# A change to a kernel

A Trainium2 kernel in Tile. Each change is traced through the code before it is run; then its result is given, and at the end why.

## The inputs

From the reference program:

~~~python
kernel_name = 'mk_gnn_preln_d1_gnn_r8_3a1a56'
_drawn_inputs = setup_inputs
def setup_inputs(seed: int=0):
    np.random.seed(seed)
    _w = jnp.asarray
    def _rec_inputs():
        import jax
        import jax.numpy as jnp
        _gk = jax.random.key(seed)
        x = -0.0009044 + 1 * jax.random.normal(jax.random.fold_in(_gk, 1), (12500, 32), jnp.float32)
        src = jax.random.randint(jax.random.fold_in(_gk, 2), (400000,), 0, 12500, jnp.int32)
        dst = jax.random.randint(jax.random.fold_in(_gk, 3), (400000,), 0, 12500, jnp.int32)
        _o = jnp.argsort(dst, stable=True)
        src = src[_o]
        dst = dst[_o]
        edge_attr_32 = 0.000196303 + 1.00016 * jax.random.normal(jax.random.fold_in(_gk, 11), (400000, 32), jnp.float32)
        return (x, src, dst, edge_attr_32)
    x, src, dst, edge_attr_32 = _rec_inputs()
    def _L0_gnn_setup():
        import jax, jax.numpy as jnp
        import numpy as np
        N_NODES = 6250
        N_EDGES = 100000
        X_DIM = 32
        E_DIM = 32
        HID = 64
        OUT = 32
        key = jax.random.key(seed)
        ks = jax.random.split(key, 6)
        x = jax.random.normal(ks[0], (N_NODES, X_DIM), dtype=jnp.float32)
        edge_index = jax.random.randint(ks[1], (2, N_EDGES), 0, N_NODES, dtype=jnp.int64)
        edge_attr = jax.random.normal(ks[2], (N_EDGES, E_DIM), dtype=jnp.float32)
        in_dim = 2 * X_DIM + E_DIM
        W1 = jax.random.normal(ks[3], (in_dim, HID), dtype=jnp.float32) * (1.0 / np.sqrt(in_dim))
        b1 = jnp.zeros((HID,), dtype=jnp.float32)
        W2 = jax.random.normal(ks[4], (HID, OUT), dtype=jnp.float32) * (1.0 / np.sqrt(HID))
        b2 = jnp.zeros((OUT,), dtype=jnp.float32)
        return {'x': x, 'edge_index': edge_index, 'edge_attr': edge_attr, 'W1': W1, 'b1': b1, 'W2': W2, 'b2': b2}
    _L0_gnn_all = _L0_gnn_setup()
    _L0_gnn_in = {k: v for k, v in _L0_gnn_all.items() if k in ('W1', 'b1', 'W2', 'b2')}
    del _L0_gnn_all
    return {'x': x, 'src': src, 'dst': dst, 'edge_attr_32': edge_attr_32, 'L0_gnn_W1': _L0_gnn_in['W1'], 'L0_gnn_b1': _L0_gnn_in['b1'], 'L0_gnn_W2': _L0_gnn_in['W2'], 'L0_gnn_b2': _L0_gnn_in['b2']}
def setup_inputs(seed=0):
    import zlib
    import numpy as np
    out = dict(_drawn_inputs(seed))
    spreads = {'L0_gnn_b1': (0.0, 0.1), 'L0_gnn_b2': (0.0, 0.1)}
    factors = {}
    for name, (base, spread) in spreads.items():
        noise = np.random.default_rng([zlib.crc32(name.encode()), seed]).standard_normal(out[name].shape)
        drawn = base * np.exp(spread * noise) if base else spread * noise
        out[name] = jnp.asarray(drawn.astype(out[name].dtype))
    for name, factor in factors.items():
        out[name] = (out[name] * factor).astype(out[name].dtype)
    return out
~~~

## The kernel

This version passes the check below. Parts that the changes do not touch are left out, as marked.

~~~python
from contextlib import ExitStack
import concourse.bass as bass
import concourse.tile as tile
from concourse import mybir
from concourse.masks import make_identity
from concourse._compat import with_exitstack
F32 = mybir.dt.float32
F32R = mybir.dt.float32r
F16 = mybir.dt.float16
BF16 = mybir.dt.bfloat16
I32 = mybir.dt.int32
AF = mybir.ActivationFunctionType
ALU = mybir.AluOpType
AX = mybir.AxisListType
DRAM = bass.MemoryType.DRAM
PSUM = bass.MemoryType.PSUM
SP = mybir.EngineType.SP
PE = mybir.EngineType.PE
DVE = mybir.EngineType.DVE
ACT = mybir.EngineType.Activation
POOL = mybir.EngineType.Pool
P = 128
N = 12500
E = 400000
D = 32
HID = 64
NT = 98
NP = P * NT
NS = 4
W = 32
ROWS = 24
SHIFT = 8
C = 512
J = C // P
K = C // D
HALF = K // 2
NCH = 196
S = NCH * C
SE = E // NS
TS = S // P
EP = NS * S
KEYS = 4
LOAD = 4
A1 = 7
A0 = NT // A1
MM = 4
MMC = range(2, NCH - 2)
MMX = [17 + 2 * (k * 83 // 34) for k in range(34)]
TILES = len(MMC) * MM
PLACES = TILES + len(MMX)
SLOTS = 48
PAD = 16
PAD_HOT = 24
PAD_ZERO = 32
SOME = 3
AHEAD = 4
BLOCK = 14
NB = NCH // BLOCK
FIRST = 16
LATE = NCH - 8
PIECE = 2 * A0
GP = 3
HELD = {0: (3, 'b1'), 2: (3, 'b2'), 4: (3, 'b3'), 6: (3, 'n0'), 8: (2, 'ht'), 10: (2, 'a1'), 12: (2, 'tr'), 14: (2, 'a2'), 16: (2, 'l2'), 18: (2, 'a3'), 20: (2, 'lv'), 22: (2, 'b0')}
SOON = {(3, 0): 'a0', (3, 6): 'a2', (4, 0): 'a3', (4, 6): 'b0', (5, 0): 'b1', (5, 6): 'b2'}
ROUND = 12582912.0
LOW = 1e30
BY_ACT = range(A1 - 3, A1)
BY_ACT_LATE = range(A1 - 5, A1)
ZERO = 392
WEIGHTS = 6 * HID + D + 2
EPS = 1e-5
def ap(t, offset, dims):
    return bass.AP(tensor=t.tensor, offset=t.offset + offset, ap=dims)
@with_exitstack
def gnn_kernel(ctx, tc, x, src, src_mm, src_x, src_t, dst, dst_ext, lo, lo_c, ends_b, edge_attr, weights, w1, w2, b2, out):
    nc = tc.nc
    const = ctx.enter_context(tc.tile_pool(name="const", bufs=1))
    dram = ctx.enter_context(tc.tile_pool(name="dram", bufs=1, space=DRAM))
    gathered = ctx.enter_context(tc.tile_pool(name="gathered", bufs=14))
    h_d = dram.tile([NP, D], F32, name="h_d")
    q_d = dram.tile([NP, HID], F32, name="q_d")
    pen_d = dram.tile([EP], BF16, name="pen_d")
    top_d = dram.tile([NP, D], F32, name="top_d")
    key_d = dram.tile([(TILES + len(MMX)) * P], F16, name="key_d")
    acc_d = dram.tile([NP, D], F32, name="acc_d")
    v_d = dram.tile([P, D], F32, name="v_d")
    src_i = const.tile([P, NCH, K], I32, name="src_i")
    nc.sync.dma_start(src_i[:, :MMC.start].rearrange("p c t -> p (c t)"), src[:, :MMC.start * K])
    xs = const.tile([P, NT, D], F32, name="xs")
    x_rows = x
    x_v = x.rearrange("(p t) f -> p t f", p=P)
    h_v = h_d.rearrange("(p t) f -> p t f", p=P)
    pieces = [slice(k, min(k + PIECE, NT)) for k in range(0, NT, PIECE)]
    nc.scalar.dma_start(xs[:, pieces[GP]], x_v[:, pieces[GP]])
    for k in range(GP):
        (nc.sync, nc.scalar)[k % 2].dma_start(xs[:, pieces[k]], x_v[:, pieces[k]])
    nc.sync.dma_start(src_i[:, MMC.start:].rearrange("p c t -> p (c t)"), src[:, MMC.start * K:])
    lo_i = const.tile([1, NCH, NS], I32, name="lo_i")
    nc.sync.dma_start(lo_i, lo_c.rearrange("(o c) s -> o c s", o=1))
    ident = const.tile([P, P], F32, name="ident")
    make_identity(nc, ident)
    counts = const.tile([P, W + A1 + A0], F32, name="counts")
    nc.gpsimd.iota(counts[:, :W], pattern=[[1, W]], base=1, channel_multiplier=0,
                   allow_small_or_imprecise_dtypes=True)
    nc.gpsimd.iota(counts[:, W:W + A1], pattern=[[1, A1]], base=0, channel_multiplier=A1,
                   allow_small_or_imprecise_dtypes=True)
    nc.gpsimd.iota(counts[:, W + A1:], pattern=[[1, A0]], base=0, channel_multiplier=0,
                   allow_small_or_imprecise_dtypes=True)
    below = const.tile([P, NCH // 2, 2], F32, name="below")
    key_n = const.tile([P, A1], F32, name="key_n")
    nc.gpsimd.iota(key_n, pattern=[[-1, A1]], base=0, channel_multiplier=-A1,
                   allow_small_or_imprecise_dtypes=True)
    hs = const.tile([P, 2, A1, D, A0], F32R, name="hs")
    start = const.tile([P, 2], F32, name="start")
    for s in range(NS):
        nc.gpsimd.iota(start[s * W:(s + 1) * W], pattern=[[-SHIFT, 2]], base=0, channel_multiplier=-1,
                       allow_small_or_imprecise_dtypes=True)
    place_k = const.tile([P, TILES + SLOTS], F32, name="place_k")[:, :PLACES]
    src_xi = const.tile([P, SLOTS], I32, name="src_xi")[:, :len(MMX)]
    nc.sync.dma_start(src_xi, src_x)
    wt = const.tile([P, WEIGHTS], F32, name="wt")
    nc.scalar.dma_start(wt, weights)
    wq = wt[:, 0:4 * HID]
    w1a = wt[:, 4 * HID:5 * HID]
    w1c = wt[:, 5 * HID:6 * HID]
    w2x = wt[:, 6 * HID:6 * HID + D]
    b2c = wt[:, WEIGHTS - 2:WEIGHTS - 1]
    b1c = wt[:, WEIGHTS - 1:WEIGHTS]
    ones_p = const.tile([P, P], F32, name="ones")
    nc.vector.memset(ones_p, 1.0)
    ones = ones_p[:, :1]
    lane = const.tile([P, 1], F32, name="lane")
    nc.gpsimd.iota(lane, pattern=[[0, 1]], base=0, channel_multiplier=1, allow_small_or_imprecise_dtypes=True)
    sound = const.tile([P, 1], F32, name="sound")
    eps = const.tile([P, 1], F32, name="eps")
    nc.vector.memset(eps, EPS)
    bad = const.tile([P, NB + 5, 2], F32, name="bad")
    nc.vector.memset(bad[:, NB:], 0.0)
    general_i = const.tile([1, 1], I32, name="general_i")
    late_lo = const.tile([P, NCH - 1 - LATE], F32, name="late_lo")
    def gather(c):
        n = min(K - MM * (c in MMC), (SE - c * C) // D) - (c in MMX)
        parts = []
        for k in range(0, n, SOME):
            parts.append(gathered.tile([P, SOME, D], F32, name="gh"))
            for i in range(min(SOME, n - k)):
                ins = nc.gpsimd.indirect_dma_start(
                    out=parts[-1][:, i, :], out_offset=None, in_=h_d[:, :],
                    in_offset=bass.IndirectOffsetOnAxis(ap=src_i[:, c, k + i:k + i + 1], axis=0))
                hold(c, k + i, ins)
        return parts
    if PAD:
        const.tile([P, PAD], F32, name="pad")
    early = ctx.enter_context(tc.tile_pool(name="early", bufs=2))
    raws = []
    def raw_gather(i):
        raws.append(early.tile([P, HALF, D], F32, name="xg", bufs=3))
        for k in range(HALF):
            nc.gpsimd.indirect_dma_start(
                out=raws[i][:, k, :], out_offset=None, in_=x[:, :],
                in_offset=bass.IndirectOffsetOnAxis(ap=src_i[:, i // 2, i % 2 * HALF + k:i % 2 * HALF + k + 1],
                                                    axis=0))
    for i in range(3):
        raw_gather(i)
    early_ps = ctx.enter_context(tc.tile_pool(name="early_ps", bufs=1, space=PSUM))
    ctx.enter_context(tc.manual_schedule(engines={SP, PE, DVE, ACT, POOL}))
    consts = early_ps.tile([P, C], F32, name="consts")[:, :W + A1 + A0]
# ... lines 168 to 175 left out
    def passes(iteration, name, ins):
        passed[iteration, name] = ins
    def hold(c, i, ins):
        at = HELD.get(i + c % 2 * (K - MM))
        if at and c // 2 - at[0] >= 0:
            waiting.append((ins, (c // 2 - at[0], at[1])))
        if (c, i) in SOON:
            waiting.append((ins, (0, SOON[c, i])))
    waiting = []
    hts = {}
    loaded_b, ats = {}, {}
    def group(out, of, last=None):
        nc.vector.tensor_scalar(out, of, 1.0 / A0, 0.5 / A0 - 0.5, op0=ALU.mult, op1=ALU.add)
        nc.vector.tensor_scalar(out, out, ROUND, None, op0=ALU.add)
        nc.vector.tensor_scalar(out if last is None else last, out, ROUND, None, op0=ALU.subtract)
    def places(start, stop):
        se = src_i[:, MMC.start + start:MMC.start + stop, K - MM:]
        pk = place_k[:, :len(MMC) * MM].rearrange("p (c m) -> p c m", m=MM)[:, start:stop]
        group(pk, se)
        nc.vector.scalar_tensor_tensor(pk, pk, -float(A0), se, op0=ALU.mult, op1=ALU.add)
    extras = {}
    def places_x():
        pk = place_k[:, TILES:]
        group(pk, src_xi)
        nc.vector.scalar_tensor_tensor(pk, pk, -float(A0), src_xi, op0=ALU.mult, op1=ALU.add)
    def load_key_x(c):
        if c in MMX:
            small = early.tile([P, P // 2 + A0], F32, name="kx", bufs=2)
            key = small[:, :P // 2].bitcast(F16)
            nc.scalar.dma_start(key, ap(key_d, (TILES + MMX.index(c)) * P, [[0, P], [1, P]]))
            extras[c] = key, small[:, P // 2:], []
    def one_hot_x(c):
        if c in MMX:
            key, mask, spaces = extras[c]
            for k in range(0, A1, 2):
                if k:
                    spaces.append(early.tile([P, HALF, D], F32R, name="xg", bufs=3).rearrange("p k d -> p (k d)"))
                else:
                    spaces.append(early.tile([P, ZERO], F32R, name="zero", bufs=1)[:, :2 * P])
# ... lines 215 to 220 left out
    def load_keys(c, queue=nc.scalar):
        if c in MMC and (c - MMC.start) % KEYS == 0:
            n = min(KEYS, MMC.stop - c)
            kb = early.tile([P, KEYS, MM * P], F16, name="kb", bufs=2)
            queue.dma_start(kb[:, :n], ap(key_d, (c - MMC.start) * MM * P,
                                           [[0, P], [MM * P, n], [1, MM * P]]))
            for k in range(n):
                keys[c + k] = kb[:, k]
    def hot_of(c):
        if PAD_HOT and not hots:
            early.tile([P, PAD_HOT], F32, name="pad_hot", bufs=1)
        if c not in hots:
            hots[c] = early.tile([P, A1, MM * P], F32R, name="hot", bufs=2)
        return hots[c]
    def one_hots(c, start, stop):
        if c not in MMC:
            return
        n = stop - start
        if n == 0:
            return
        nc.vector.tensor_tensor(hot_of(c)[:, start:stop], keys[c][:, None, :].to_broadcast([P, n, MM * P]),
                                key_ps[:, start:stop, None].to_broadcast([P, n, MM * P]), op=ALU.is_equal)
    def by_act(c):
        return BY_ACT_LATE if c >= NCH - 5 else BY_ACT
    def one_hots_act(c):
        if c not in MMC:
            return
        for k in by_act(c):
            away = early.tile([P, MM * P], F32, name="away", bufs=2)
            nc.scalar.activation(away, keys[c], AF.Square, bias=key_n[:, k:k + 1])
            nc.scalar.activation(hot_of(c)[:, k], away, AF.Relu, bias=ones, scale=-1.0)
    def mask_of(c):
        if c in MMC:
            masks[c] = early.tile([P, MM, A0], F32, name="mask", bufs=2)
            nc.vector.tensor_tensor(
                masks[c], place_ps[:, None, :].to_broadcast([P, MM, A0]),
                place_k[:, (c - MMC.start) * MM:(c - MMC.start + 1) * MM, None].to_broadcast([P, MM, A0]),
                op=ALU.is_equal)
    def tile(c, m):
        if c not in MMC or m == MM and c not in MMX:
            return
        if m == 0:
            mm_rows[c] = early.tile([P, MM, D], F32, name="gm", bufs=4)
        if m < MM:
            hot = [hots[c][:, k, m * P:(m + 1) * P] for k in range(A1)]
            mask, row = masks[c][:, m], mm_rows[c][:, m]
        else:
            _, mask, spaces = extras.pop(c)
            hot = [spaces[k // 2][:, k % 2 * P:(k % 2 + 1) * P] for k in range(A1)]
            row = gh[c][-1][:, SOME - 1]
        po = early_ps.tile([P, C], F32, name="pv", bufs=3)[:, :D * A0]
        for k in range(A1):
            for part in range(2):
                ins = nc.tensor.matmul(po, hot[k], hs[:, part, k].rearrange("p f a -> p (f a)"),
                                 start=(k == 0 and part == 0), stop=(k == A1 - 1 and part == 1))
        if m == 0 and c % 2 == 0:
            passes(c // 2 - 2, "n0", ins)
        passes(c // 2 - 1, "ab"[c % 2] + str(m), ins)
        of_group = po.rearrange("p (f a) -> p f a", a=A0)
        one = early.tile([P, D, A0], F32, name="one", bufs=2)
        nc.vector.tensor_tensor(one, of_group, mask[:, None, :].to_broadcast([P, D, A0]), op=ALU.mult)
        nc.vector.tensor_reduce(row, one, axis=AX.X, op=ALU.max)
    turned = set()
    def to_features(c, part):
# ... lines 285 to 287 left out
        if c not in hts:
            hts[c] = early.tile([P, K, D], F32, name="ht", bufs=4)
# ... lines 290 to 306 left out
    def load_block(b, queue=nc.scalar):
        edges = early.tile([P, 2, NS * BLOCK, J], I32, name="di")
        queue.dma_start(edges, dst[:, b])
        ends = early.tile([P, 2, NS * BLOCK], I32, name="ends")
        queue.dma_start(ends, ap(ends_b, b * 2 * NS * BLOCK, [[0, P], [NS * BLOCK, 2], [1, NS * BLOCK]]))
        loaded_b[b] = edges[:, 0], edges[:, 1], ends[:, 0], ends[:, 1]
    def make_block(b):
        di, dn, lo_b, hi_b = loaded_b.pop(b)
        at = ats[b] = early.tile([P, NS * BLOCK, J], F32, name="at")
        step = early.tile([P, NS * BLOCK, J], F32, name="step", bufs=1)
        wide = early.tile([P, NS * BLOCK], F32, name="wide", bufs=1)
        nc.vector.tensor_tensor(at, di, lo_b[:, :, None].to_broadcast([P, NS * BLOCK, J]), op=ALU.subtract)
        nc.vector.tensor_tensor(step, di, dn, op=ALU.is_gt)
        nc.vector.tensor_reduce(bad[:, b, 0:1], step, axis=AX.XY, op=ALU.max)
        nc.vector.tensor_tensor(step, di, dn, op=ALU.not_equal)
        nc.vector.scalar_tensor_tensor(at, at, 1.0, step, op0=ALU.add, op1=ALU.mult)
        nc.vector.tensor_tensor(wide, hi_b, lo_b, op=ALU.subtract)
        nc.vector.tensor_reduce(bad[:, b, 1:2], wide, axis=AX.X, op=ALU.max)
    with tc.tile_pool(name="nodes", bufs=1) as pool, tc.tile_pool(name="nodes_ps", bufs=2, space=PSUM) as ps:
        sp = pool.tile([P, TILES + len(MMX)], I32, name="sp")
        nc.scalar.dma_start(sp, src_mm)
        load_block(0, nc.sync)
        if PAD_ZERO:
            early.tile([P, PAD_ZERO], F32, name="pad_zero", bufs=1)
        zero = early.tile([P, ZERO], F32, name="zero", bufs=1)
        nc.vector.memset(zero, 0.0)
        h = pool.tile([P, NT, D], F32, name="h")
        sq = pool.tile([P, NT, D], F32, name="sq")
        lo_w = pool.tile([P, NCH], I32, name="lo_w")
        nc.scalar.dma_start(lo_w, ap(lo, 0, [[NCH, NS], [0, W], [1, NCH]]))
        shares = [(pool.tile([P, 2, PIECE], F32, name=f"st{k}"), r) for k, r in enumerate(pieces)]
        def total(out, of):
            nc.vector.tensor_reduce(out, of, axis=AX.X, op=ALU.add)
        def norm_1(st, sq, h, of):
            n = of.shape[1]
            total(st[:, 0, :n], of)
            nc.vector.scalar_tensor_tensor(h, st[:, 0, :n, None].to_broadcast([P, n, D]), -1.0 / D, of,
                                           op0=ALU.mult, op1=ALU.add)
            nc.scalar.activation(sq, h, AF.Square)
        def norm_2(st, sq):
            n = sq.shape[1]
            total(st[:, 1, :n], sq)
            nc.scalar.activation(st[:, 0, :n], st[:, 1, :n], AF.Sqrt, scale=1.0 / D, bias=eps)
        def norm_3(st, h):
            n = h.shape[1]
            nc.vector.reciprocal(st[:, 1, :n], st[:, 0, :n])
            nc.vector.scalar_tensor_tensor(h, h, 0.0, st[:, 1, :n, None].to_broadcast([P, n, D]),
                                           op0=ALU.max, op1=ALU.mult)
        raw_st, raw_sq = {}, {}
        def raw_1(i):
            raw_st[i] = early.tile([P, 2, HALF], F32, name="xt", bufs=2)
            if i // 2 not in hts:
                hts[i // 2] = early.tile([P, K, D], F32, name="ht", bufs=4)
            raw_sq[i] = hts[i // 2][:, i % 2 * HALF:(i % 2 + 1) * HALF]
            norm_1(raw_st[i], raw_sq[i], raws[i], raws[i])
        def raw_2(i):
            norm_2(raw_st[i], raw_sq[i])
        def raw_3(i):
            norm_3(raw_st[i], raws[i])
            nc.vector.transpose(raw_sq[i].rearrange("p k e -> p (k e)"),
                                raws[i].rearrange("p k f -> p (k f)"))
# ... lines 368 to 379 left out
        def q_transpose(i):
            fours = steps[i]
            rows = fours[0][1] * D
            hp = ps.tile([P, 4, P], F32, name="hp")
            for j, (k, n) in enumerate(fours):
                nc.tensor.transpose(hp[:n * D, j], h[:, k:k + n].rearrange("p t f -> p (t f)"), ident)
            hts_q.append(pool.tile([P, 4, P], F32, name="hq", bufs=2))
            nc.vector.tensor_copy(hts_q[i][:rows, :len(fours)], hp[:rows, :len(fours)])
        def q_multiply(i):
            fours = steps[i]
            qs = pool.tile([P, 16, HID], F32, name="qs", bufs=4)
            for j in range(0, len(fours), 2):
                two = fours[j:j + 2]
                pp = ps.tile([P, 8, HID], F32, name="pp", bufs=2)
                for m, (k, n) in enumerate(two):
                    nc.tensor.matmul(pp[:, 4 * m:4 * m + n].rearrange("p t o -> p (t o)"), hts_q[i][:n * D, j + m],
                                     wq[:n * D, :n * HID], start=True, stop=True)
                k, n = two[0][0] - fours[0][0], sum(n for _, n in two)
                nc.scalar.activation(qs[:, k:k + n], pp[:, :n], AF.Copy)
            k, n = fours[0][0], sum(n for _, n in fours)
            nc.sync.dma_start(q_v[:, k:k + n], qs[:, :n])
        def parts_of(k):
            r = pieces[k]
            g = slice(r.start // A0, r.stop // A0)
            return [h[:, r].rearrange("p (g a) f -> p g a f", a=A0)] + \
                [hs[:, part, g].rearrange("p g f a -> p g a f") for part in range(2)]
        def split_1(k):
            hr, h1, _ = parts_of(k)
            nc.scalar.activation(h1, hr, AF.Copy)
        def split_2(k):
            hr, h1, h2 = parts_of(k)
            nc.vector.tensor_tensor(h2, hr, h1, op=ALU.subtract)
        for k in range(2):
            split_1(k)
            q_transpose(k)
        key = pool.tile([P, TILES + len(MMX)], F32, name="key")
        key16 = pool.tile([P, TILES + len(MMX)], F16, name="key16")
        group(key, sp, key16)
        nc.sync.dma_start(key_d.rearrange("(p e) -> p e", p=P), key16)
        load_keys(MMC.start, nc.sync)
        de = pool.tile([P, EP // P + 1], I32, name="de")
        nc.sync.dma_start(de, ap(dst_ext, 0, [[EP // P, P], [1, EP // P + 1]]))
        for i in range(len(steps)):
            q_multiply(i)
            if i + 2 < len(steps):
                q_transpose(i + 2)
            if i < 5:
                (raw_2, raw_3, raw_1)[i % 3](i // 3 + i % 3 // 2)
            if i == 1:
                raw_gather(3)
            if i < len(pieces):
                split_2(i)
                if i + 2 < len(pieces):
                    split_1(i + 2)
        one_hots(2, 0, BY_ACT.start)
        one_hots_act(2)
        raw_1(2)
        places(0, FIRST)
        mask_of(2)
        raw_2(2)
        raw_3(2)
        nc.vector.tensor_tensor(late_lo, start[:, 0:1].to_broadcast([P, NCH - 1 - LATE]), lo_w[:, LATE:NCH - 1],
                                op=ALU.subtract)
        nc.vector.tensor_tensor(below, start[:, None, :].to_broadcast([P, NCH // 2, 2]), lo_w.rearrange("p (c x) -> p c x", x=2)[:, :, 0:1]
                                .to_broadcast([P, NCH // 2, 2]), op=ALU.subtract)
        pen = pool.tile([P, EP // P], BF16, name="pen")
        for k in range(0, EP // P, EP // P // 4):
            r = slice(k, k + EP // P // 4)
            nc.vector.tensor_tensor(pen[:, r], de[:, k + 1:k + 1 + EP // P // 4], de[:, r], op=ALU.not_equal)
            nc.scalar.activation(pen[:, r], pen[:, r], AF.Copy, scale=-LOW)
        nc.sync.dma_start(pen_d.rearrange("(p e) -> p e", p=P), pen)
    ea_v = edge_attr.rearrange("s f e -> (s f) e")
    with tc.tile_pool(name="edges", bufs=3) as pool, tc.tile_pool(name="edges_ps", bufs=1, space=PSUM) as ps:
        loaded = {}
        wide = {}
        windows = {}
        ofs = {}
        bases = {}
        banks = {}
        fetched = {}
        late_x = {}
        old = src_i[:, MMC.start:LATE - 4].rearrange("p c t -> p (c t)").bitcast(F32)
        late = {}
        edges = {}
        q_two = ap(q_d, 0, [[HID, NP - SHIFT], [SHIFT * HID, 2], [1, HID]])
        def load_edges(c):
            if c < NCH:
                n = min(LOAD, NCH - c) * C
                edges[c] = pool.tile([P, LOAD * C], F32, name="ea", bufs=2)
                nc.sync.dma_start(edges[c][:, :n], ea_v[:, c * C:c * C + n])
        def load_wide(t, of, c, n, queue):
            if c:
                queue.dma_start(t[:, :n], ap(of[0], of[1] + c * C, [[S, NS], [0, D], [1, n]]))
            else:
                for s in range(NS):
                    queue.dma_start(t[s * D:(s + 1) * D, :n], ap(of[0], of[1] + s * S, [[0, D], [1, n]]))
        def load(c, queue=nc.scalar):
            if c % LOAD == 0:
                n = min(LOAD, NCH - c) * C
                if c not in edges:
                    load_edges(c)
                ea = edges.pop(c)
                db = pool.tile([P, LOAD * C], I32, name="db", bufs=2)
                pb = pool.tile([P, LOAD * C], BF16, name="pb", bufs=2)
                if c:
                    load_wide(db, (dst_ext, 1), c, n, queue)
                    load_wide(pb, (pen_d, 0), c, n, queue)
                wide[c] = db, pb
                for k in range(c, min(c + LOAD, NCH)):
                    loaded[k] = [t[:, (k - c) * C:(k - c + 1) * C] for t in (ea, db, pb)]
            if c % 2 == 0:
                _, base = nc.values_load_multi_w_load_instructions(
                    lo_i[0:1, c:c + 2], engines=[SP], min_val=0, max_val=N,
                    skip_runtime_bounds_check_because="dst is a node, or N where the host pads")
                for k in range(2):
                    bases[c + k] = base[k * NS:(k + 1) * NS]
                fetched[c // 2] = pool.tile([P, 2, HID], F32, name="qf", bufs=3)
                for s in range(NS):
                    nc.sync.dma_start(fetched[c // 2][s * W:(s + 1) * W], q_two[bass.ds(bases[c][s], W)])
            windows[c] = bases.pop(c)
        def late_load(c, x, k):
            if c not in late_x:
                at = 2 * (NT - 64) * D + (c - LATE) // 2 * 4 * D
                late_x[c] = old[:, at:at + 4 * D].rearrange("p (i x f) -> p i x f", i=2, x=2)
            for i, t in enumerate((x_rows, h_d)[:1 + (c < NCH - 2)]):
                nc.sync.dma_start(late_x[c][k * W:(k + 1) * W, i, x, :], t[bass.ds(windows[c + x][k], W), :])
        def late_loads(c):
            for x in range(1 + (c < NCH - 2)):
                for k in range(NS):
                    late_load(c, x, k)
        def window_hots(c):
            if c < NCH - 2:
                of = ofs[c] = pool.tile([P, C], F32, name="of", bufs=2)
            else:
                if c == NCH - 2:
                    last_of.append(early.tile([P, KEYS, MM * P], F16, name="kb", bufs=2))
                of = ofs[c] = last_of[0][:, c % 2 * 2:c % 2 * 2 + 2].rearrange("p k e -> p (k e)").bitcast(F32)
            nc.scalar.activation(of, loaded[c][1], AF.Square, bias=below[:, c // 2, c % 2:c % 2 + 1])
            nc.scalar.activation(of, of, AF.Relu, bias=ones, scale=-1.0)
        last_of = []
        def lasts(c, last=None):
            if last is None:
                last = pool.tile([P, J, NS, W], F32R, name="last", bufs=2)
            at = ats[c // BLOCK].rearrange("p (s c) j -> p s c j", s=NS)[:, :, c % BLOCK].rearrange("p s j -> p j s")
            nc.vector.tensor_tensor(last, count_ps[:, None, None, :].to_broadcast([P, J, NS, W]),
                                    at[:, :, :, None].to_broadcast([P, J, NS, W]), op=ALU.is_equal)
            return last
        def blocks(c):
            return min(J, -(-(SE - c * C) // P))
        def add_b2(c, sm):
            n = blocks(c) * P
            sb = pool.tile([P, C], F32, name="sb", bufs=2)
            nc.scalar.activation(sb[:, :n], sm[:, :n], AF.Identity, bias=b2c)
            return sb
        def leave_1(c, sb):
            px = early_ps.tile([P, C], F32, name="pv", bufs=3).rearrange("p (j q) -> p j q", j=J)
            n = blocks(c)
            for j in range(n):
                passes(c // 2 + 1, "tr", nc.tensor.transpose(px[:, j, :], sb[:, j * P:(j + 1) * P], ident))
            so = pool.tile([P, J, 2, P], F32R, name="so", bufs=2)
            nc.scalar.activation(so[:, :n, 0], px[:, :n], AF.Copy)
            return so, px
        def leave_rest(c, so):
            n = blocks(c)
            nc.vector.tensor_tensor(so[0][:, :n, 1], so[1][:, :n], so[0][:, :n, 0].bitcast(F32), op=ALU.subtract)
        def leave_2(c, sos, last):
            n = 1 + (c < NCH - 2)
            pw = early_ps.tile([P, C], F32, name="pv", bufs=3)[:, :n * 2 * P]
            pw = pw.rearrange("p (x h q) -> p x h q", x=n, h=2)
            for x in range(2):
                for j in range(blocks(c + x)):
                    ins = nc.tensor.matmul(pw[:, x % n], last[x][:, j].rearrange("p s w -> p (s w)"),
                                           sos[x][0][:, j], start=(j == 0 and x < n),
                                           stop=(j == blocks(c + x) - 1 and x >= 2 - n))
            passes(c // 2 + 1, "lv", ins)
            wo = pool.tile([P, 2, P], F32, name="wo", bufs=2)
            if c < NCH - 6:
                nc.scalar.activation(wo, pw[:, :, 0], AF.Copy)
            else:
                nc.vector.tensor_copy(wo[:, :n], pw[:, :, 0])
            nc.vector.tensor_tensor(wo[:, :n], pw[:, :, 1], wo[:, :n], op=ALU.add)
            if c >= LATE:
                late[c] = wo
                return
            for x in range(2):
                base = windows.pop(c + x)
                for k in range(NS):
                    ins = nc.sync.dma_start(top_d[bass.ds(base[k], ROWS), :], wo[k * W:k * W + ROWS, x, k * D:(k + 1) * D])
                    if c == LATE - 2:
                        apart(ins, "stripes", before.get(k))
                        before[k] = ins
                        late_load(LATE, x, k)
        before = {}
        def apart(ins, group, after=None):
            tc.declare_no_dep(ins.ins, group=group, keep=[after.ins] if after is not None else [],
                              reason="the rows of two stripes, or of two late windows, are not the same")
            tc.add_to_no_dep_group(group, ins.ins)
        def late_rows_of(c):
            wo, n = late[c], 1 + (c < NCH - 2)
            late[c] = ow = late_x[c][:, n - 1]
            for k in range(NS):
                g = slice(k * W, (k + 1) * W)
                nc.vector.tensor_tensor(ow[g, :n], wo[g, :n, k * D:(k + 1) * D], ow[g, :n], op=ALU.max if n == 2 else ALU.add)
            if n == 2:
                nc.vector.tensor_tensor(ow, ow, late_x[c][:, 0], op=ALU.add)
            else:
                nc.vector.tensor_tensor(ow[:, 0], ow[:, 0], ew, op=ALU.max)
# ... lines 587 to 589 left out
        def rows_of(i, r, spaces):
            shares[i] = r, [t.rearrange("p (t f) -> p t f", f=D)[:, :r.stop - r.start] for t in spaces]
            for t, of in zip(shares[i][1], (top_v, h_v)):
                nc.sync.dma_start(t, of[:, r])
        def finish(i):
            r, (t, of_h) = shares.pop(i)
            nc.vector.tensor_tensor(t, t, of_h, op=ALU.max)
            nc.vector.tensor_tensor(t, t, xs[:, r], op=ALU.add)
            nc.sync.dma_start(out_v[:, r], t)
        def late_rows():
            k = NCH - 1 - LATE
            at = pool.tile([P, k], I32, name="late_i", bufs=1)
            nc.vector.tensor_scalar(at, late_lo, -1.0, None, op0=ALU.mult)
            to = pool.tile([P, k], I32, name="late_o", bufs=1)
            near = pool.tile([P, k], F32, name="near", bufs=1)
            other = pool.tile([P, k], F32, name="other", bufs=1)
            unsound = pool.tile([P, 1], F32, name="unsound", bufs=1)
# ... lines 607 to 612 left out
            nc.vector.tensor_scalar(near, near, sound, lane, op0=ALU.mult, op1=ALU.add)
            nc.vector.scalar_tensor_tensor(to, other, float(NP), near, op0=ALU.mult, op1=ALU.add)
            return at, to
        def rows_next(at):
            ew = pool.tile([P, D], F32, name="ew", bufs=1)
            nc.gpsimd.indirect_dma_start(
                out=ew, out_offset=None, in_=out[:, :],
                in_offset=bass.IndirectOffsetOnAxis(ap=at[:, NCH - 2 - LATE:], axis=0))
            return ew
        def late_out(c):
            ow = late.pop(c)
            for x in range(1 + (c < NCH - 2)):
                k = c - LATE + x
                nc.gpsimd.memset(idle, 0.0)
                apart(nc.gpsimd.indirect_dma_start(
                    out=out[:, :], out_offset=bass.IndirectOffsetOnAxis(ap=late_o[:, k:k + 1], axis=0),
                    in_=ow[:, x, :], in_offset=None, bounds_check=NP - 1, oob_is_err=False), "late")
        def into_ph(ph, pairs, start, stop):
            for s in range(NS):
                g = slice(s * D, (s + 1) * D)
                for x, (w, e) in enumerate(pairs):
                    ins = nc.tensor.matmul(ph[s][x * HID:(x + 1) * HID], w[g], e[g], start=start, stop=stop)
            return ins
        def edges_into(c):
            two = [ps.tile([P, 2, C], F32, name=f"ph{k}") for k in range(NS // 2)]
            ph = [two[s // 2][:, s % 2] for s in range(NS)]
            banks[c] = two
            passes(c // 2, "ea", into_ph(ph, [(w1c, loaded[c + x][0]) for x in range(2)], True, False))
            return ph
        def windows_into(c, ph):
            of = [ofs.pop(c + x) for x in range(2)]
            q = fetched.pop(c // 2)
            into_ph(ph, [(q[:, x], of[x]) for x in range(2)], False, False)
        def rows_into(c, ph):
            ht = [hts.pop(c + x).rearrange("p k e -> p (k e)") for x in range(2)]
            passes(c // 2, "ht", into_ph(ph, [(w1a, ht[x]) for x in range(2)], False, True))
        def relu(c):
            hid = []
            for of in banks.pop(c):
                two = pool.tile([P, 2, C], F32, name="hid", bufs=2)
                nc.scalar.activation(two, of, AF.Relu, bias=b1c)
                hid += [two[:, k] for k in range(2)]
            return hid
        def second_layer(c, hid):
            pv = [early_ps.tile([P, C], F32, name="pv", bufs=3) for x in range(2)]
            for s in range(NS):
                for x in range(2):
                    g = slice(x * HID, (x + 1) * HID)
                    ins = nc.tensor.matmul(pv[x][s * D:(s + 1) * D], w2x[g], hid[s][g], start=True, stop=True)
            passes(c // 2, "l2", ins)
            return pv
        def scan(c, pv, before):
            found = []
            for x in range(2):
                if found:
                    before = found[-1]
                found.append(pool.tile([P, C], F32, name="sm", bufs=2))
                n = blocks(c + x) * P
                nc.vector.tensor_tensor_scan(found[-1][:, :n], loaded.pop(c + x)[2][:, :n], pv[x][:, :n],
                                             -LOW if before is None else before[:, C - 1:C], op0=ALU.add, op1=ALU.max)
            return found
# ... lines 674 to 707 left out
        for c in range(0, NCH - 4, 2):
# ... lines 709 to 718 left out
            if c == LATE + 2:
                ea = pool.tile([P, LOAD * C], F32, name="ea", bufs=2)
# ... lines 721 to 743 left out
            if c:
                tile(a, 3)
                leave_2(c - 2, so, last)
                if c > LATE:
                    late_rows_of(c - 2)
            one_hots_act(a + 2)
            load_keys(a + KEYS)
            load_key_x(b + 2)
            if c:
                to_features(a, 3)
                to_features(a, J)
            if c == LATE + 2:
                finish(1)
            if c:
                tile(b, 0)
                to_features(b, 0)
            ph = edges_into(c + 2)
            last = [lasts(c + x) for x in range(2)]
            one_hots(a + 2, 0, 2)
            if c == LATE + 2:
                finish(2)
            if c:
                tile(b, 1)
            to_features(b, 1)
            one_hots(a + 2, 2, by_act(a + 2).start)
            mask_of(a + 2)
            one_hot_x(b)
            if c:
                tile(b, 2)
            to_features(b, 2)
            if c == LATE + 2:
                lasts_2 = early.tile([P, A1, MM * P], F32R, name="hot", bufs=2).rearrange("p k e -> p (k e)")
                lasts_2 = lasts_2[:, :4 * C].rearrange("p (x j s w) -> p x j s w", x=4, j=J, s=NS)
                lasts_2 = [lasts(a + x, lasts_2[:, x]) for x in range(4)]
            if c == 2 * AHEAD:
                places(FIRST, len(MMC))
                places_x()
            if (c + 4) % BLOCK == 0 and (c + 4) // BLOCK < NB:
                make_block((c + 4) // BLOCK)
            for k in range(a + 2, min(a + 4, NCH)):
                gh[k] = gather(k)
            for k in range(a, a + 2 if c < NCH - 6 else NCH):
                window_hots(k)
            if c == LATE:
                db = pool.tile([P, LOAD * C], I32, name="db", bufs=2).bitcast(F32)
                half, n = LOAD * C // 2, (NT - 64) * D
                rows_of(0, slice(0, 32), [db[:, :half], db[:, half:]])
                rows_of(2, slice(64, NT), [old[:, :n], old[:, n:2 * n]])
            if c:
                tile(b, 3)
            tile(b, MM)
            to_features(b, 3)
            to_features(b, J)
            windows_into(c + 2, ph)
            tile(a + 2, 0)
            if a + 2 < NCH - 2:
                to_features(a + 2, 0)
            if c == (NB - 1) * BLOCK + 2:
                bp = early_ps.tile([P, C], F32, name="pv", bufs=3)[:, 0:1]
                nc.tensor.matmul(bp, ones_p, worst, start=True, stop=True)
                nc.vector.tensor_copy(general_i, bp[0:1])
                nc.vector.tensor_scalar(sound, bp, 1.0, 1.0, op0=ALU.min, op1=ALU.subtract)
                late_i, late_o = late_rows()
            if c == (NB - 1) * BLOCK:
                nc.vector.tensor_scalar(bad[:, :NB, 1], bad[:, :NB, 1], float(ROWS), None, op0=ALU.is_ge)
                own = lo_i.rearrange("p (c x) s -> p c x s", x=2)
                half = NCH // 4
                for k in range(2):
                    r = slice(k * half, (k + 1) * half)
                    gap = early.tile([P, NS * BLOCK, J], F32, name="step", bufs=1).rearrange("p a b -> p (a b)")
                    gap = gap[0:1, :half * NS].rearrange("p (c s) -> p c s", s=NS)
                    nc.vector.tensor_tensor(gap, own[:, r, 1], own[:, r, 0], op=ALU.subtract)
                    nc.vector.tensor_scalar(gap, gap, float(SHIFT), None, op0=ALU.is_lt)
                    nc.vector.tensor_reduce(bad[0:1, NB + 3, k:k + 1], gap, axis=AX.XY, op=ALU.max)
                    n = half - k
                    nc.vector.tensor_tensor(gap[:, :n], own[:, r.start + 1:r.start + 1 + n, 0], own[:, r.start:r.start + n, 0],
                                            op=ALU.subtract)
                    nc.vector.tensor_scalar(gap[:, :n], gap[:, :n], float(SHIFT + W - 1), None, op0=ALU.is_gt)
                    nc.vector.tensor_reduce(bad[0:1, NB + 4, k:k + 1], gap[:, :n], axis=AX.XY, op=ALU.max)
                near = bad[0:1, NB:NB + 3].rearrange("p a b -> p (a b)")
                for k, of in enumerate(((NCH - 3, 0), (NCH - 2, LATE))):
                    nc.vector.tensor_tensor(near[:, k * (NS - 1):(k + 1) * (NS - 1)], lo_i[:, of[0], :NS - 1],
                                            lo_i[:, of[1], 1:], op=ALU.subtract)
                nc.vector.tensor_scalar(near, near, float(-W), None, op0=ALU.is_gt)
                worst = pool.tile([P, 1], F32, name="worst", bufs=1)
                nc.vector.tensor_reduce(worst, bad, axis=AX.XY, op=ALU.max)
        for ins, at in waiting:
            if at not in passed:
                continue
            tc.add_manual_dep(ins.ins, passed[at].ins.name,
                              mybir.DependencyInfo(mybir.DependencyClass.Sync, mybir.DependencyReason.DATA))
        c = NCH - 4
        idle = pool.tile([P, 1], F32, name="idle", bufs=1)
        nc.gpsimd.drain()
        ew = rows_next(late_i)
        late_out(LATE)
        rows_into(c, ph)
        hid = relu(c)
        so = [leave_1(c - 2 + x, sbs[x]) for x in range(2)]
        for x in range(2):
            for part in range(J + 1):
                to_features(c + 2 + x, part)
        for x in range(2):
            leave_rest(c - 2 + x, so[x])
        pv = second_layer(c, hid)
        ph = edges_into(c + 2)
        windows_into(c + 2, ph)
        rows_into(c + 2, ph)
        sms = scan(c, pv, sm)
        sbs = [add_b2(c, sms[0])]
        hid = relu(c + 2)
        sbs.append(add_b2(c + 1, sms[1]))
        leave_2(c - 2, so, last)
        late_rows_of(c - 2)
        late_out(c - 2)
        pv = second_layer(c + 2, hid)
        so = [leave_1(c + x, sbs[x]) for x in range(2)]
        sms = scan(c + 2, pv, sms[-1])
        for x in range(2):
            leave_rest(c + x, so[x])
        sbs = [add_b2(c + 2 + x, sms[x]) for x in range(2)]
        leave_2(c, so, lasts_2[:2])
        late_rows_of(c)
        late_out(c)
        so = [leave_1(c + 2 + x, sbs[x]) for x in range(2)]
        for x in range(2):
            leave_rest(c + 2 + x, so[x])
        leave_2(c + 2, so, lasts_2[2:])
        late_rows_of(c + 2)
        late_out(c + 2)
        flag = nc.values_load(general_i[0:1, 0:1], min_val=0, max_val=P)
    with tc.tile_pool(name="out", bufs=1) as pool:
        acc = pool.tile([P, NT, D], F32, name="acc")
        part = pool.tile([P, NT, D], F32, name="part")
        with tc.If(flag > 0):
            with tc.tile_pool(name="general", bufs=1) as gp, tc.tile_pool(name="general_ps", bufs=1, space=PSUM) as ps:
                acc_v = acc_d.rearrange("(p t) f -> p (t f)", p=P)
                nc.vector.memset(acc, 0.0)
                nc.sync.dma_start(acc_v, acc.rearrange("p t f -> p (t f)"))
                lower = gp.tile([P, P], F32, name="lower")
                nc.gpsimd.iota(lower, pattern=[[-1, P]], base=0, channel_multiplier=1,
                               allow_small_or_imprecise_dtypes=True)
                nc.vector.tensor_scalar(lower, lower, 0.0, None, op0=ALU.is_gt)
                w1f = gp.tile([3 * D, HID], F32, name="w1f")
                nc.sync.dma_start(w1f, w1)
                w2f = gp.tile([HID + 1, D], F32, name="w2f")
                nc.sync.dma_start(w2f[:HID], w2)
                nc.sync.dma_start(w2f[HID:], b2[None, :])
                hid = gp.tile([HID + 1, P], F32, name="hid1")
                nc.vector.memset(hid[HID:], 1.0)
                dst_t = dst_ext[1:1 + EP].rearrange("(s t p) -> s t p", s=NS, p=P)
                ea_t = edge_attr.rearrange("s f (t p) -> s t f p", p=P)
                with tc.For_i(0, TS, 1) as i:
                    for s in range(NS):
                        d_ap = dst_t[s, bass.ds(i, 1), :]
                        dc = gp.tile([P, 1], I32, name="dc")
                        dr = gp.tile([P, P], I32, name="dr")
                        sc = gp.tile([P, 1], I32, name="sc")
                        nc.sync.dma_start(dc, d_ap.rearrange("o p -> p o"))
                        nc.sync.dma_start(dr, d_ap.to_broadcast([P, P]))
                        nc.sync.dma_start(sc, src_t[s, bass.ds(i, 1), :].rearrange("o p -> p o"))
                        xg = gp.tile([P, 2 * D], F32, name="xg")
                        for k, idx in ((0, sc), (1, dc)):
                            nc.gpsimd.indirect_dma_start(
                                out=xg[:, k * D:(k + 1) * D], out_offset=None, in_=h_d[:, :],
                                in_offset=bass.IndirectOffsetOnAxis(ap=idx[:, :1], axis=0))
                        xt = gp.tile([3 * D, P], F32, name="xt")
                        nc.sync.dma_start(xt[2 * D:], ea_t[s, bass.ds(i, 1)].rearrange("o f p -> (o f) p"))
                        pg = ps.tile([2 * D, P], F32, name="pg")
                        nc.tensor.transpose(pg, xg, ident)
                        nc.vector.tensor_copy(xt[:2 * D], pg)
                        p1 = ps.tile([HID, P], F32, name="p1")
                        nc.tensor.matmul(p1, w1f, xt, start=True, stop=True)
                        nc.scalar.activation(hid[:HID], p1, AF.Relu, bias=b1c[:HID])
                        p2 = ps.tile([P, D], F32, name="p2")
                        nc.tensor.matmul(p2, hid, w2f, start=True, stop=True)
                        ve = gp.tile([P, D], F32, name="ve")
                        nc.vector.tensor_copy(ve, p2)
                        nc.sync.dma_start(v_d, ve)
                        sb = gp.tile([P, P, D], F32, name="sb")
                        nc.sync.dma_start(sb, v_d[None, :, :].to_broadcast([P, P, D]))
                        dcf = gp.tile([P, 1], F32, name="dcf")
                        nc.vector.tensor_copy(dcf, dc)
                        eq = gp.tile([P, P], F32, name="eq")
                        nc.vector.tensor_scalar(eq, dr, dcf, None, op0=ALU.is_equal)
                        nc.vector.tensor_tensor(sb, sb, eq[:, :, None].to_broadcast([P, P, D]), op=ALU.mult)
                        top = gp.tile([P, D], F32, name="top")
                        nc.vector.tensor_reduce(top, sb.rearrange("p j f -> p f j"), axis=AX.X, op=ALU.max)
                        nc.vector.tensor_tensor(eq, eq, lower, op=ALU.mult)
                        rep = gp.tile([P, 1], F32, name="rep")
                        nc.vector.tensor_reduce(rep, eq, axis=AX.X, op=ALU.max)
                        nc.vector.scalar_tensor_tensor(rep, rep, float(NP), dcf, op0=ALU.mult, op1=ALU.add)
                        to = gp.tile([P, 1], I32, name="to")
                        nc.vector.tensor_copy(to, rep)
                        old = gp.tile([P, D], F32, name="old")
                        nc.gpsimd.indirect_dma_start(
                            out=old, out_offset=None, in_=acc_d[:, :],
                            in_offset=bass.IndirectOffsetOnAxis(ap=dc[:, :1], axis=0))
                        nc.vector.tensor_tensor(top, top, old, op=ALU.max)
                        nc.gpsimd.indirect_dma_start(
                            out=acc_d[:, :], out_offset=bass.IndirectOffsetOnAxis(ap=to[:, :1], axis=0),
                            in_=top, in_offset=None, bounds_check=NP - 1, oob_is_err=False)
                nc.sync.dma_start(acc.rearrange("p t f -> p (t f)"), acc_v)
# ... lines 947 to 950 left out
def kernel(x, src, dst, edge_attr_32, L0_gnn_W1, L0_gnn_b1, L0_gnn_W2, L0_gnn_b2):
# ... lines 952 to 957 left out
    def stripes(a, fill):
        out = np.full((NS, S) + a.shape[1:], fill, a.dtype)
        out[:, :SE] = a.reshape((NS, SE) + a.shape[1:])
        return out
# ... lines 962 to 972 left out
    for a in range(4):
        g = slice(a * D, (a + 1) * D)
        wt[g, a * HID:(a + 1) * HID] = w1[D:2 * D]
        wt[g, 4 * HID:5 * HID] = w1[:D]
        wt[g, 5 * HID:6 * HID] = w1[2 * D:]
        wt[g, WEIGHTS - 2] = np.asarray(L0_gnn_b2)
    for a in range(2):
        g = slice(a * HID, (a + 1) * HID)
        wt[g, 6 * HID:6 * HID + D] = w2
        wt[g, WEIGHTS - 1] = np.asarray(L0_gnn_b1)
    arrays = {
# ... lines 984 to 1002 left out
    args = [
        nc.dram_tensor(f"in_{name}", a.shape, mybir.dt.from_np(a.dtype), kind="ExternalInput").ap()
        for name, a in arrays.items()
    ]
    args.append(nc.dram_tensor("out_0", (NP, D), F32, kind="ExternalOutput").ap())
# ... lines 1008 to 1012 left out
~~~

## The check

Each version is built for the chip and then run in the instruction-level simulator with its race detector on. The run must end, and the outputs must be finite and agree with the reference within bounds. A version can fail by a data race, a semaphore race, a deadlock, NaN or inf, wrong values, a read of memory that it has not written, or a refusal by the build. The simulator fills memory that was never written with NaN and refuses most reads of bytes that still belong to an earlier tile. Tile gives a tile its slot at its first write; tiles of one tag take their slots in the order in which the code first writes them, while other ready work may be reordered; a deadlock over slots is found when the kernel is built.

## Change 1, to the kernel above

~~~diff
--- before.py
+++ after.py
@@ -28,7 +28,8 @@
 NP = P * NT
 NS = 4
 W = 32
-ROWS = 24
+ROWS = 23
+NEAR = 31
 SHIFT = 8
 C = 512
 J = C // P
@@ -494,8 +495,10 @@
                 for k in range(2):
                     bases[c + k] = base[k * NS:(k + 1) * NS]
                 fetched[c // 2] = pool.tile([P, 2, HID], F32, name="qf", bufs=3)
+                if c < 6:
+                    nc.vector.memset(fetched[c // 2], 0.0)
                 for s in range(NS):
-                    nc.sync.dma_start(fetched[c // 2][s * W:(s + 1) * W], q_two[bass.ds(bases[c][s], W)])
+                    nc.sync.dma_start(fetched[c // 2][s * W:s * W + NEAR], q_two[bass.ds(bases[c][s], NEAR)])
             windows[c] = bases.pop(c)
         def late_load(c, x, k):
             if c not in late_x:
@@ -818,7 +821,7 @@
                     n = half - k
                     nc.vector.tensor_tensor(gap[:, :n], own[:, r.start + 1:r.start + 1 + n, 0], own[:, r.start:r.start + n, 0],
                                             op=ALU.subtract)
-                    nc.vector.tensor_scalar(gap[:, :n], gap[:, :n], float(SHIFT + W - 1), None, op0=ALU.is_gt)
+                    nc.vector.tensor_scalar(gap[:, :n], gap[:, :n], float(SHIFT + NEAR - 1), None, op0=ALU.is_gt)
                     nc.vector.tensor_reduce(bad[0:1, NB + 4, k:k + 1], gap[:, :n], axis=AX.XY, op=ALU.max)
                 near = bad[0:1, NB:NB + 3].rearrange("p a b -> p (a b)")
                 for k, of in enumerate(((NCH - 3, 0), (NCH - 2, LATE))):
~~~

### Trace

1. The hunks in order.
- Hunk 1: `ROWS` goes from 24 to 23, and `NEAR = 31` is new. `ROWS` sizes the `top_d` stores in `leave_2` and the `is_ge` threshold on `bad[:, :NB, 1]`.
- Hunk 2: a VectorE memset of `fetched[c // 2]` is added for `c < 6` (tag `qf`, [128, 2, 64] fp32, `bufs=3`). The four DMAs now fill 31 of each 32 partitions.
- Hunk 3: the `is_gt` threshold on `gap`, reduced into `bad[0:1, NB + 4]`, goes from 39 to 38.

2. What the new DMAs write. For s = 0 to 3, `fetched[c // 2][s * W:s * W + NEAR]` covers partitions 0-30, 32-62, 64-94 and 96-126. Partitions 31, 63, 95 and 127 get no DMA write. The source `q_two[bass.ds(bases[c][s], NEAR)]` is one row shorter than before, so it stays inside the old range. Both sides are [31, 2, 64] fp32, so there is no cast on the SP queue.

3. The memset. It writes an fp32 SBUF tile from partition 0, which is legal for VectorE. The DMAs overwrite bytes of the same tile, and Tile tracks that write after write on the tile. VectorE is under `manual_schedule`, but for c = 0, 2, 4 the three slots have no earlier `qf` tile, so the memsets wait on no release. The calls of `load` are not printed, so their VectorE neighbours cannot be listed. No cycle shows in the printed lines.

4. Who reads the tile. `windows_into` does `q = fetched.pop(c // 2)` and calls `into_ph(ph, [(q[:, x], of[x]) ...], False, False)`. There `g = slice(s * D, (s + 1) * D)` with D = 32, and `nc.tensor.matmul(..., w[g], e[g], ...)` takes `q[:, x][g]` as the stationary operand. That operand spans all 32 partitions of each stripe, so partitions 31, 63, 95 and 127 are read. The diff leaves this read unchanged.

5. The loop by hand, one `qf` tile per even c, three slots.
- c = 0, 2, 4: tiles 0, 1, 2 take the three slots. The memset writes all 128 partitions, and partition 31 reads 0.0 under the tile's own name.
- c = 6: tile 3 has `c < 6` false, so there is no memset. Its first write is the DMA to partitions 0-30, and it takes a slot freed by an earlier `qf` tile.
- c = 100 and c = 194: tiles 50 and 97 are handled the same way.

Question: does anything write partition 31 under tile 3's name before `windows_into(6, ph)`? `fetched` is written only in `load`, by the memset and the four DMAs. The 512 bytes (2 x 64 x 4) of partition 31 were last written by the memset of an earlier tile. The matmul with s = 0, x = 0 reads `q[0:32, 0]`, including 256 of those bytes. The simulator refuses a matmul's read like this one of bytes that still belong to an earlier tile, so this access fails.

6. Would the values matter? The stale bytes are zeros, so the product with row 31 of `of` is 0. On the chip this would be numerically harmless whenever the one-hot row 31 is empty, which hunk 3 is meant to guard. The refusal concerns ownership of the bytes rather than their value, and it happens before any NaN or wrong sum could arise.

7. `ROWS = 23`. The store becomes `top_d[bass.ds(base[k], ROWS), :]` from `wo[k * W:k * W + ROWS, ...]`, with fewer rows on both sides and in bounds. A chunk holds 512 sorted edges at 400000 / 12500 = 32 edges a node, so it spans about 16 nodes. For a full chunk of 512 edges `wide = hi_b - lo_b` sits near 16, well under 23. If it reached 23, `is_ge` would raise `bad`, and `general_i` would select the general path. Whether the 23 stored rows hold all of a chunk's nodes depends on `wide` staying under 23, which that same test guards. The construction of `ends_b` in `kernel` is left out. All of this comes after c = 6.

8. Hunk 3. The gap between bases two chunks apart is about 32 nodes. A gap above 38 sets the flag and sends the run through the general path at the end. It is evaluated at `c == (NB - 1) * BLOCK` = 182, long after tile 3 has been read, so it cannot forestall step 5.

9. Weighing. The build should accept the change: there is no growth in space, and the operands are legal. The stale read of step 5 is certain on every schedule and for any data, and it is met at the windows matmul for chunk pair 6 and 7. The threshold effects of steps 7 and 8 are only possible, come later, and are guarded. The forecast is a refused read of another tile's bytes in partition 31 of the fourth `qf` tile.

Verdict before the run: it reads memory that it has not written, or goes out of bounds (chance of passing: 4 in 100).

### Result

The version read memory that it had not written, or went out of bounds.

~~~text
RuntimeError: Attempt to read data for sbuf tensor qf_1061 (id: 137) accessed memory that's potentially conflicting with
  - qf_497 (line 497, id: 72)
~~~

## Trying a fix

Step 5 found this fault: `qf_1061` is its tile 3, the first one with `c < 6` false, and `qf_497` is the first `qf` tile, numbered by its memset on line 497, whose bytes in partitions 31, 63, 95 and 127 the new tile never overwrites. A repair can keep those partitions unread or write them each time; narrowing the windows matmul adds no VectorE wait.

~~~diff
--- before.py
+++ after.py
@@ -631,7 +631,7 @@
                     out=out[:, :], out_offset=bass.IndirectOffsetOnAxis(ap=late_o[:, k:k + 1], axis=0),
                     in_=ow[:, x, :], in_offset=None, bounds_check=NP - 1, oob_is_err=False), "late")
-        def into_ph(ph, pairs, start, stop):
+        def into_ph(ph, pairs, start, stop, rows=D):
             for s in range(NS):
-                g = slice(s * D, (s + 1) * D)
+                g = slice(s * D, s * D + rows)
                 for x, (w, e) in enumerate(pairs):
                     ins = nc.tensor.matmul(ph[s][x * HID:(x + 1) * HID], w[g], e[g], start=start, stop=stop)
@@ -646,5 +646,5 @@
             of = [ofs.pop(c + x) for x in range(2)]
             q = fetched.pop(c // 2)
-            into_ph(ph, [(q[:, x], of[x]) for x in range(2)], False, False)
+            into_ph(ph, [(q[:, x], of[x]) for x in range(2)], False, False, NEAR)
         def rows_into(c, ph):
             ht = [hts.pop(c + x).rearrange("p k e -> p (k e)") for x in range(2)]
~~~

The windows matmuls now read exactly the 31 partitions per stripe that the DMAs fill, for every chunk pair, so no `qf` byte of an earlier tile is read. The edge and row matmuls keep 32. The dropped one-hot row is covered by the threshold of 38. Outputs, spaces and instruction order stay as they were. The remaining risks are a refusal of a 31-row operand starting at partition 96, and coverage of `top_d` by 23 rows; both look small. Chance of passing: 85 in 100.

The patched version passed the check.

The pass shows that no read of the windows matmuls now meets another tile's bytes and that 31-row operands build; the patched version was not run on a chip. It cures the fault and keeps every hunk, though the `c < 6` memset now feeds no read. "numbered by its memset on line 497" is false: line 497 is the `tile()` call, the memset 499. The threshold of 38 guards the dropped row only for x = 1 and only where a next pair follows; for x = 0, and for pair 194, the guard rests on the `ROWS` test, and the lines that build its `ends_b` are left out.

## Why change 1 failed

The rule comes from the check's statement and the message: for most reads, bytes must be written under the tile's own name before they are read. In the kernel before the change, the four DMAs of `W` rows protected the same read. The first reader of the skipped partitions is likely the first matmul of `windows_into(6, ph)`, which the message does not name.

On a chip the stale bytes would likely be the memset zeros, so only the checker objects (not run).

The trace in hindsight. Step 5 decided it. The last sentence of step 7, "All of this comes after c = 6", is false: `leave_2(c - 2, so, last)` runs under `if c:`, so the `ROWS`-row stores of `leave_2(0)` and `leave_2(2)` stand in the trips c = 2 and c = 4, before `windows_into(6, ph)` at the end of trip c = 4; the `is_ge` test at c = 182 does come later. In step 3, "wait on no release" looks at `qf` tiles alone; the `edges` pool opens after `nodes` closes, and the printed lines do not rule out that it takes bytes of that pool. Neither point touches step 5. The message confirms a conflict between two `qf` tiles but does not give the chunk. Step 3 rested on the unprinted calls of `load`; the result shows that the build accepted the memsets and the run reached the read. Step 7 rested on the left-out construction of `ends_b` and on estimated spans; the patched version keeps `ROWS = 23` and the threshold 38, so neither gave wrong values on these inputs in the simulator.

To carry over. When a change shrinks a DMA into a rotating pool tile while the reader still spans the full tile, check that every `tile()` instance writes the skipped partitions itself, or that the reader skips them too; a memset on the first `bufs` trips covers those tiles alone.
